# Two-layer decoder with recurrent mixing, attention, routed experts and quantised projection

A Trainium2 kernel in raw Bass, and a series of changes to it. Each change is traced through the code, then its result is given.

The kernel handles 32 sequences in groups of `GS = 4`. Each group is one block in which the five engines run their own instruction streams, ordered only by semaphores. In the stage of `h_tensor`, `h_scalar`, `h_vector` and `h_gpsimd`, 16 units of eight heads pass through PSUM: scores in banks 0 to 3, transposed probabilities in banks 4 and 5, weighted values in bank 6 and projections in bank 7. Two units make one `n`, four `n` make one of the two attentions, and `e_tensor` with `e_scalar` hands the normalised `x` of the first attention to the second as `xT`. `h_ring` counts DVE's reads of values and projections alternately, while `h_pv`, `h_wo`, `e_xtp` and `e_xt` count the matching steps on PE and ACT.

## The inputs

The reference program's inputs, by name, type and shape:

~~~text
x: float32 [32, 128, 128]
ctx_1024: float32 [32, 128, 128]
L0_attn_ddlerp_w: float32 [128, 128]
L0_attn_mix_r: float32 [128]
L0_attn_mix_k: float32 [128]
L0_attn_mix_v: float32 [128]
L0_attn_mix_g: float32 [128]
L0_attn_mix_w: float32 [128]
L0_attn_r_w: float32 [128, 128]
L0_attn_k_w: float32 [128, 128]
L0_attn_v_w: float32 [128, 128]
L0_attn_g_w: float32 [128, 128]
L0_attn_w_w: float32 [128, 128]
L0_attn_out_w: float32 [128, 128]
L0_attn_gn_weight: float32 [128]
L0_attn_gn_bias: float32 [128]
L0_xattn_wq_w: float32 [128, 1024]
L0_xattn_wq_b: float32 [1024]
L0_xattn_wk_w: float32 [128, 1024]
L0_xattn_wk_b: float32 [1024]
L0_xattn_wv_w: float32 [128, 1024]
L0_xattn_wv_b: float32 [1024]
L0_xattn_mk: float32 [1, 128, 1024]
L0_xattn_mv: float32 [1, 128, 1024]
L0_xattn_wo_w: float32 [1024, 128]
L0_xattn_wo_b: float32 [128]
L0_ffn_router_w: float32 [8, 128]
L0_ffn_w1: float32 [8, 512, 128]
L0_ffn_b1: float32 [8, 512]
L0_ffn_w2: float32 [8, 128, 512]
L0_ffn_b2: float32 [8, 128]
L1_attn_mask: int32 [2, 256]
L1_attn_Wq: float32 [128, 128]
L1_attn_Wk: float32 [128, 128]
L1_attn_Wv: float32 [128, 128]
L1_attn_gq: float32 [8]
L1_attn_bq: float32 [8]
L1_attn_gk: float32 [8]
L1_attn_bk: float32 [8]
L1_attn_Wo: float32 [128, 128]
L1_attn_bo: float32 [128]
L1_xattn_W_proj: float32 [128, 128]
L1_xattn_b_proj: float32 [128]
L1_ffn_weight: float32 [128, 128]
L1_ffn_bias: float32 [128]
L1_ffn_delta_w: float32 [128, 4]
L1_ffn_delta_act: float32 [1]
~~~

## The kernel

This version passes the check below. Parts that the changes do not touch are left out, as marked.

~~~python
from contextlib import ExitStack
import concourse.bass as bass
from concourse import mybir
F32 = mybir.dt.float32
F32R = mybir.dt.float32r
BF16 = mybir.dt.bfloat16
U32 = mybir.dt.uint32
I32 = mybir.dt.int32
ALU = mybir.AluOpType
ACT = mybir.ActivationFunctionType
AX = mybir.AxisListType
D = 128
T = 128
SEQS = 32
GS = 4
GROUPS = SEQS // GS
N = GS * T
H = 16
DH = D // H
DK = 64
MEM = 128
KEYS = T + MEM
E = 8
F = 512
FC = F // D
LN_EPS = 1e-5
GN_EPS = 0.00064
NEG = -1e30
EXP_MHALF = 0.6065306597126334
LN2 = 0.6931471805599453
ROUND = 1.5 * 2.0 ** 23
BLK = 32
NB = D // BLK
def bcast(ap, axis, n):
    shape = list(ap.shape)
    shape.insert(axis, n)
    return ap.unsqueeze(axis).to_broadcast(shape)
KEPT_SEMS = ("ld_a", "ld_b", "ld_m")
SEMS = (
# ... lines 40 to 42 left out
    "a_xn", "b_xn", "c_xn", "d_xn", "e_xn", "f_xn", "b_xtp", "c_xtp", "d_xtp", "e_xtp",
    "b_xt", "c_xh", "c_xl", "c_xt", "d_xt", "e_xt",
    "dve",
    "a_pe", "a_read", "a_th", "a_fac", "a_dif", "a_lerp", "a_dec", "a_kv", "a_scan", "a_o", "a_og", "a_x",
    "b_qp", "b_kp", "b_vp", "b_k", "b_v", "b_q", "b_x",
    "b_s", "b_max", "b_exp", "b_norm", "b_pt", "b_pts", "b_pv", "b_ot", "b_wo", "b_add",
    "c_lg", "c_th", "c_thin", "c_gate", "c_gtp", "c_gt", "c_b2", "c_w1", "c_h", "c_w2", "c_acc",
    "d_qkv", "d_sq", "d_qkn", "d_qkp", "d_q", "d_k", "vm_0", "d_vm", "e_vm",
    "h_km0", "h_km", "h_s", "h_max", "h_exp", "h_norm", "h_pt", "h_pts", "h_ptv", "h_pv", "h_ring", "h_wo",
    "f_xq", "f_tp", "f_t", "f_mm", "f_yb", "f_y",
)
def decoder(nc, d):
    ctx = ExitStack()
    with ctx:
        def sb(name, shape, dt=F32):
            return ctx.enter_context(nc.sbuf_tensor(name, shape, dt))
        S = {n: ctx.enter_context(nc.semaphore(n)) for n in SEMS}
        nums = [s.num for s in S.values()]
        for n in KEPT_SEMS:
            S[n] = ctx.enter_context(nc.semaphore(n))
        assert max(nums) - min(nums) == len(nums) - 1
        all_sems = range(min(nums), max(nums) + 1)
        P = ctx.enter_context(nc.psum_tensor("P", [128, 8, 512], F32))
        ident = sb("ident", [128, 128])
# ... lines 67 to 82 left out
        mv = sb("mv", [128, H * DK])
        wo = sb("wo", [128, 8, 128])
        rw = sb("rw", [128, E])
        w1h = sb("w1h", [128, E * FC, 128], F32R)
# ... lines 87 to 90 left out
        wD = sb("wD", [128, 3 * 128])
        wDo = sb("wDo", [128, 128])
        gbqk = sb("gbqk", [128, 4])
        wE = sb("wE", [128, 128])
        bias4 = sb("bias4", [128, 4, 128])
        wqT = sb("wqT", [128, 128])
# ... lines 97 to 114 left out
        QT, KT, V = big1, big2, big3
# ... lines 116 to 121 left out
        XS = sb("XS", [128, GS, T + 1])
        vm = sb("vm", [128, GS, 4, 128])
        pr = sb("pr", [128, 3, 1024])
        ptS = sb("ptS", [128, 2, 1024])
        oTh = sb("oTh", [128, 2, 128])
        oT = vm[:, :, :, :].rearrange("p b a n -> p (b a n)").rearrange("p (k c n) -> p k c n", k=2, c=8)
        nm = sb("nm", [128, 3, 8])
# ... lines 129 to 158 left out
        def link(eng, ins):
            dve_steps[0] += 1
            ins.then_inc(S["dve"], 1)
            eng.wait_ge(S["dve"], dve_steps[0])
        def quantise_parts(eng, dst, src, n, factor):
# ... lines 164 to 168 left out
            def scale():
# ... lines 170 to 173 left out
                if n == 1:
                    link(eng, nc.vector.tensor_tensor(sc, sc, factor, ALU.mult))
                else:
                    link(eng, nc.vector.tensor_scalar(sc, sc, factor, None, ALU.mult))
                link(eng, nc.vector.reciprocal(rc, sc))
            def scaled():
                link(eng, nc.vector.tensor_tensor(v[0], s, bcast(rc, 2, BLK), ALU.mult))
                link(eng, nc.vector.tensor_scalar(v[0], v[0], 6.0, -6.0, ALU.min, ALU.max))
                link(eng, nc.vector.tensor_scalar(v[1].bitcast(U32), v[0].bitcast(U32), 0x7FFFFFFF, None,
                                                  ALU.bitwise_and))
            def spacing():
                link(eng, nc.vector.tensor_scalar(v[1], v[1], 1.0, 4.0, ALU.max, ALU.min))
                link(eng, nc.vector.tensor_scalar(v[1].bitcast(U32), v[1].bitcast(U32), 0x7F800000, None,
                                                  ALU.bitwise_and))
                link(eng, nc.vector.scalar_tensor_tensor(out=v[2], in0=v[1], scalar=0.5 * ROUND, in1=v[0],
                                                         op0=ALU.mult, op1=ALU.add))
            def rounding():
                link(eng, nc.vector.scalar_tensor_tensor(out=v[0], in0=v[1], scalar=-0.5 * ROUND, in1=v[2],
                                                         op0=ALU.mult, op1=ALU.add))
                return nc.vector.tensor_tensor(o, v[0], bcast(sc, 2, BLK), ALU.mult)
            return scale, scaled, spacing, rounding
        def quantise(eng, dst, src, n, factor):
# ... lines 196 to 199 left out
            return rounding()
        def ln_heads(dve, s, seqs, src):
            k = s % 3
            for b in seqs:
                nc.vector.bn_stats(st[:, k, b, :], src[:, b, :]).then_inc(S["ln_st"], 1)
            for b in seqs:
                dve.wait_ge(S["ln_st"], GS * s + b + 1)
                nc.vector.bn_aggr(mvs[:, k, b, :], st[:, k, b, :]).then_inc(S["ln_mv"], 1)
            for b in seqs:
                dve.wait_ge(S["ln_mv"], GS * s + b + 1)
                nc.vector.tensor_scalar(ve[:, k, b:b + 1], mvs[:, k, b, 1:2], LN_EPS, None, ALU.add)\
                  .then_inc(S["ln_ve"], 1)
        def ln_pow(pool, s, seqs):
            for b in seqs:
                pool.wait_ge(S["ln_ve"], GS * s + b + 1)
                nc.gpsimd.tensor_tensor(rstd[:, s % 3, b:b + 1], ve[:, s % 3, b:b + 1], mhalf[:, b:b + 1], ALU.pow)\
                  .then_inc(S["ln_rs"], 1)
        def ln_tails(dve, s, seqs, src, dst, done):
            k = s % 3
            for b in seqs:
                dve.wait_ge(S["ln_rs"], GS * s + b + 1)
                nc.vector.tensor_scalar(dst[:, b, :], src[:, b, :], mvs[:, k, b, 0:1], rstd[:, k, b:b + 1],
                                        ALU.subtract, ALU.mult).then_inc(S[done], 1)
        ALL = range(GS)
        def layer_norm(dve, s, src, dst, done):
            ln_heads(dve, s, ALL, src)
            ln_tails(dve, s, ALL, src, dst, done)
        def inv_sqrt(dve, v, y, t):
# ... lines 228 to 250 left out
        def xn_transposes(pe, stage, bank):
            pe.wait_ge(S[stage + "_xn"], GS)
            for b in range(GS):
                m = nc.tensor.transpose(P[:, bank, b * T:(b + 1) * T], xn[:, b, :], ident[:, :])
            m.then_inc(S[stage + "_xtp"], 1)
        def xn_channel(act, stage, bank, dst):
            act.wait_ge(S[stage + "_xtp"], 1)
            nc.scalar.copy(dst, P[:, bank, :]).then_inc(S[stage + "_xt"], 1)
        def a_bank(u):
            return P[:, 7, :]
        def b3(t):
            return t.rearrange("p (b t) -> p b t", b=GS)
        def a_use(pe, u):
            pe.wait_ge(S["a_read"], u)
# ... lines 265 to 269 left out
        def a_tensor_dd(pe):
            pe.wait_ge(S["a_read"], 1)
            nc.tensor.matmul(a_bank(1), wA[:, 0, :], XS[:, :, 0:T], start=True, stop=True).then_inc(S["a_pe"], 1)
# ... lines 273 to 304 left out
        def a_got(act, u):
            act.wait_ge(S["a_pe"], u + 1)
        def a_scalar_norm(act):
            a_got(act, 0)
            nc.scalar.copy(XS[:, :, 1:T + 1], b3(a_bank(0))).then_inc(S["a_read"], 1)
# ... lines 310 to 314 left out
        def a_scalar_r(act):
            a_got(act, 2)
            nc.scalar.copy(aw[:, 2, :], a_bank(2)).then_inc(S["a_read"], 1)
        def a_scalar_v(act):
            a_got(act, 3)
            nc.scalar.copy(aw[:, 6, :], a_bank(3)).then_inc(S["a_read"], 1)
        def a_scalar_k(act):
            a_got(act, 4)
            nc.scalar.copy(aw[:, 0, :], a_bank(4)).then_inc(S["a_read"], 1)
        def a_scalar_w(act):
            a_got(act, 5)
            nc.scalar.activation(aw[:, 1, :], a_bank(5), ACT.Tanh, scale=0.5).then_inc(S["a_read"], 1)
        def a_scalar_g(act):
            a_got(act, 6)
            nc.scalar.activation(aw[:, 4, :], a_bank(6), ACT.Tanh, scale=0.5)
            nc.scalar.copy(aw[:, 5, :], a_bank(6)).then_inc(S["a_read"], 1)
        def a_scalar_o(act):
            a_got(act, 7)
            nc.scalar.copy(aw[:, 7, :], a_bank(7)).then_inc(S["a_read"], 1)
        def a_scalar_og(act):
            a_got(act, 8)
            nc.scalar.copy(aw[:, 5, :], a_bank(8)).then_inc(S["a_read"], 1)
# ... lines 337 to 354 left out
            def kv(j):
                pool.wait_ge(S[f"rep_v{j // 4}"], 16)
                nc.gpsimd.tensor_tensor(KV[:, j, :], KV[:, j, :], aw[:, 0, :], ALU.mult).then_inc(S["a_kv"], 1)
# ... lines 358 to 360 left out
        def vm_zero(pool):
            pool.wait_ge(S["b_wo"], GS)
            nc.gpsimd.memset(vm[:, :, :, :], 0.0).then_inc(S["vm_0"], 1)
        def a_vector_factor(dve):
            dve.wait_ge(S["a_th"], 1)
            nc.vector.tensor_scalar(aw[:, 4, :], aw[:, 1, :], -0.5, 0.5, ALU.mult, ALU.add).then_inc(S["a_fac"], 1)
# ... lines 367 to 386 left out
        def a_vector_silu(dve):
            dve.wait_ge(S["a_read"], 7)
            link(dve, nc.vector.tensor_scalar(aw[:, 4, :], aw[:, 4, :], 0.5, 0.5, ALU.mult, ALU.add))
            link(dve, nc.vector.tensor_tensor(aw[:, 5, :], aw[:, 5, :], aw[:, 4, :], ALU.mult))
        def a_vector_scan(dve, j):
            dve.wait_ge(S["a_kv"], j + 1)
            nc.vector.tensor_tensor_scan(KV[:, j, :], aw[:, 1, :], KV[:, j, :], 0.0, ALU.mult,
                                         ALU.add).then_inc(S["a_scan"], 1)
        def a_vector_sr(dve, j):
            dve.wait_ge(S["a_scan"], j + 1)
            dve.wait_ge(S[f"rep_r{j // 4}"], 16)
            link(dve, nc.vector.tensor_tensor(KV[:, j, :], KV[:, j, :], R8[:, j, :], ALU.mult))
        def a_vector_add(dve, j):
            m = nc.vector.tensor_tensor(aw[:, 3, :], KV[:, 0, :] if j == 1 else aw[:, 3, :], KV[:, j, :], ALU.add)
            if j == DH - 1:
                m.then_inc(S["a_o"], 1)
            else:
                link(dve, m)
        def a_vector_norm(dve):
# ... lines 406 to 413 left out
        def a_vector_out(dve):
            dve.wait_ge(S["a_pe"], 10)
            nc.vector.tensor_tensor(xin[:, :, :], xin[:, :, :], b3(a_bank(9)), ALU.add).then_inc(S["a_x"], 1)
        B_UNITS = 4 * GS
        LAG_PT, LAG_PV = 2, 3
        def q_bank(c):
            return c if c < 4 else 6 + c % 2
        def b_tensor_queries(pe, lo, hi, beside_c):
            for c in range(lo, hi):
                if c >= 6:
                    pe.wait_ge(S["b_q"], c - 1)
                elif c < 4 and beside_c:
                    pe.wait_ge(S["c_acc"], E + c)
                nc.tensor.matmul(P[:, q_bank(c), :], wq[:, c * 128:(c + 1) * 128], xTb, start=True, stop=True)\
                  .then_inc(S["b_qp"], 1)
        def b_tensor_keys(pe, lo, hi):
            for c in range(lo, hi):
                if c >= 2:
                    pe.wait_ge(S["b_k"], c - 1)
                else:
                    pe.wait_ge(S["b_q"], c + 7)
                nc.tensor.matmul(P[:, 6 + c % 2, :], wk[:, c * 128:(c + 1) * 128], ctP, start=True, stop=True)\
                  .then_inc(S["b_kp"], 1)
        VB = {0: 4, 1: 5, 2: 7, 3: 7, 4: 7, 5: 0, 6: 1, 7: 2}
        def b_tensor_values(pe, chunks, before=3):
            for c in chunks:
                if c == 3:
                    pe.wait_ge(S["b_k"], 8)
                elif c == 4:
                    pe.wait_ge(S["b_v"], before + 1)
                nc.tensor.matmul(P[:, VB[c], :], ctP[:, (c // 2) * T:(c // 2 + 1) * T],
                                 wv[:, (c % 2) * 512:(c % 2 + 1) * 512], start=True, stop=True)\
                  .then_inc(S["b_vp"], 1)
# ... lines 447 to 456 left out
        def b_vector_values(dve, chunks, before=3):
            for c in chunks:
                b, half = c // 2, c % 2
                dve.wait_ge(S["b_vp"], 1 + c if c < 3 else c - 2 + before)
                nc.vector.tensor_tensor(Vt[:, b, half * 512:(half + 1) * 512], P[:, VB[c], :],
                                        bv[:, half * 512:(half + 1) * 512], ALU.add).then_inc(S["b_v"], 1)
        def b_tensor(pe, prev, nxt):
            beside = {0: lambda: b_tensor_values(pe, (0,)), 1: lambda: b_tensor_values(pe, (1, 2))}
            if prev:
                beside.update({7: lambda: f_tensor_transposes(pe), 8: lambda: f_tensor_product(pe)})
            def a_start():
                if prev:
                    pe.wait_ge(S["f_y"], 1)
                else:
                    pe.wait_ge(S["b_v"], 3)
                a_tensor_norm(pe)
            if nxt:
                beside.update({10: a_start, 11: lambda: a_tensor_dd(pe), 13: lambda: a_tensor_mix(pe, 0),
                               14: lambda: a_tensor_mix(pe, 1), 16: lambda: a_tensor_mix(pe, 2)})
            def scores(i):
                b, c0 = i // 4, 2 * (i % 4)
                if i >= 2:
                    pe.wait_ge(S["b_exp"], i - 1)
                for cc in range(2):
                    for hh in range(2):
                        bank = P[:, 2 * (i % 2) + hh, :]
                        rows = slice(64 * hh, 64 * hh + 64)
                        q = QT[rows, c0 + cc, b * T:(b + 1) * T]
                        nc.tensor.matmul(bank[:, cc * KEYS:cc * KEYS + T], q, KT[rows, c0 + cc, b * T:(b + 1) * T],
                                         start=True, stop=True)
                        m = nc.tensor.matmul(bank[:, cc * KEYS + T:(cc + 1) * KEYS], q, mkT[rows, c0 + cc, :],
                                             start=True, stop=True)
                m.then_inc(S["b_s"], 1)
            def transposes(i):
                pe.wait_ge(S["b_norm"], i + 1)
                if i == 0:
                    pe.wait_ge(S["b_v"], 3)
                if i >= 1:
                    pe.wait_ge(S["b_pts"], i)
                for h in range(4):
                    for kb in range(2):
                        m = nc.tensor.transpose(P[:, 4 + kb, h * T:(h + 1) * T],
                                                pr[:, i % 3, h * KEYS + kb * T:h * KEYS + (kb + 1) * T],
                                                ident[:, :])
                m.then_inc(S["b_pt"], 1)
            out = P[:, 6, 0:256]
            def values(i):
                b, c0 = i // 4, 2 * (i % 4)
                if i >= 1:
                    pe.wait_ge(S["b_ot"], i)
                if i >= 4 and i % 4 == 0:
                    pe.wait_ge(S["b_add"], i // 4)
                pe.wait_ge(S["b_pts"], i + 1)
                for cc in range(2):
                    for kb in range(2):
                        for hh in range(2):
                            head = 2 * (c0 + cc) + hh
                            src = Vt[:, b, head * DK:(head + 1) * DK] if kb == 0 else mv[:, head * DK:(head + 1) * DK]
                            h = 2 * hh + cc
                            m = nc.tensor.matmul(out[64 * hh:64 * hh + 64, cc * T:(cc + 1) * T], src,
                                                 ptS[:, i % 2, (kb * 4 + h) * T:(kb * 4 + h + 1) * T],
                                                 start=(kb == 0), stop=(kb == 1))
                m.then_inc(S["b_pv"], 1)
            def project(b):
                pe.wait_ge(S["b_ot"], 4 * b + 4)
                for c in range(8):
                    m = nc.tensor.matmul(out[:, 0:128], oT[:, b % 2, c, :], wo[:, c, :],
                                         start=(c == 0), stop=(c == 7))
                m.then_inc(S["b_wo"], 1)
            for i in range(B_UNITS + LAG_PV):
                if i < B_UNITS:
                    scores(i)
                u = i - LAG_PV
                if u % 4 == 0 and u >= 4:
                    project(u // 4 - 1)
                if 0 <= i - LAG_PT < B_UNITS:
                    transposes(i - LAG_PT)
                if i >= LAG_PV:
                    values(u)
                if i in beside:
                    beside[i]()
            project(GS - 1)
            if nxt:
                a_tensor_mix(pe, 3)
        def b_scalar(act, prev, nxt):
# ... lines 542 to 544 left out
            if nxt:
                beside.update({10: lambda: a_scalar_norm(act), 11: lambda: a_scalar_dd(act),
                               13: lambda: a_scalar_r(act), 14: lambda: a_scalar_v(act),
                               16: lambda: a_scalar_k(act)})
            for i in range(B_UNITS + LAG_PV):
                if LAG_PT <= i < B_UNITS + LAG_PT:
                    u = i - LAG_PT
# ... lines 552 to 554 left out
                    nc.scalar.copy(ptS[:, u % 2, :], P[:, 4:6, :].rearrange("p a n -> p (a n)"))\
                      .then_inc(S["b_pts"], 1)
                if i >= LAG_PV:
                    u = i - LAG_PV
                    b, c0 = u // 4, 2 * (u % 4)
                    act.wait_ge(S["b_pv"], u + 1)
# ... lines 561 to 574 left out
        def b_vector(dve, s, prev, nxt):
# ... lines 576 to 584 left out
            def first_beside():
                b_vector_values(dve, (0,))
                if prev:
                    ln_heads(dve, s["F"], ALL, y)
            def second_beside():
                b_vector_values(dve, (1, 2))
                if nxt:
                    dve.wait_ge(S["in_x"], 16)
                    ln_heads(dve, s["A"], (0, 1), xin)
            def third_beside():
                if prev:
                    f_vector_norm(dve, s)
                if nxt:
                    ln_heads(dve, s["A"], (2, 3), xin)
            beside.update({0: first_beside, 1: second_beside, 2: third_beside})
            nc.vector.tensor_tensor(x[:, :, :], xin[:, :, :], bcast(bias4[:, 0, :], 1, GS), ALU.add)\
              .then_inc(S["b_x"], 1)
            dve.wait_ge(S["b_x"], 1)
            def row_max(i):
                dve.wait_ge(S["b_s"], i + 1)
                if i >= 3:
                    dve.wait_ge(S["b_exp"], i - 2)
                nc.vector.tensor_reduce(nm[:, i % 3, 0:4],
                                        P[:, 2 * (i % 2):2 * (i % 2) + 2, :].rearrange("p a (h k) -> p (a h) k", k=KEYS),
                                        AX.X, ALU.max, negate=True).then_inc(S["b_max"], 1)
            def normalise(i):
                dve.wait_ge(S["b_exp"], i + 1)
                link(dve, nc.vector.reciprocal(ri[:, i % 3, 0:4], rs[:, i % 3, 0:4]))
                for h in range(4):
                    t = pr[:, i % 3, h * KEYS:(h + 1) * KEYS]
                    m = nc.vector.tensor_scalar(t, t, ri[:, i % 3, h:h + 1], None, ALU.mult)
                m.then_inc(S["b_norm"], 1)
            def add_projected(b):
                dve.wait_ge(S["b_wo"], b + 1)
                nc.vector.tensor_tensor(x[:, b, :], x[:, b, :], P[:, 6, 0:128], ALU.add).then_inc(S["b_add"], 1)
                dve.wait_ge(S["b_add"], b + 1)
            for i in range(B_UNITS + LAG_PV):
                if i < B_UNITS:
                    row_max(i)
                if i >= 7 and i % 4 == 3:
                    add_projected(i // 4 - 1)
                if 1 <= i <= B_UNITS:
                    normalise(i - 1)
                if i >= 7 and i % 4 == 3:
                    ln_heads(dve, s["C"], [i // 4 - 1], x)
                if i >= 8 and i % 4 == 0:
                    ln_tails(dve, s["C"], [i // 4 - 2], x, xn, "c_xn")
                if i in beside:
                    beside[i]()
            add_projected(GS - 1)
            ln_heads(dve, s["C"], [GS - 1], x)
            ln_tails(dve, s["C"], [GS - 1], x, xn, "c_xn")
        def c_tensor(pe, nxt):
# ... lines 638 to 657 left out
            def down(e):
# ... lines 659 to 661 left out
                for b in range(GS):
                    bank = b if e == E - 1 else 4 + e % 2
                    for c in range(FC):
                        m = nc.tensor.matmul(P[:, bank, b * T:(b + 1) * T], hT[:, e % 2, c, b * T:(b + 1) * T],
                                             w2[:, e * FC + c, :], start=(c == 0), stop=(c == FC - 1))
                    if e == E - 1 or b == GS - 1:
                        m.then_inc(S["c_w2"], 1)
                    if nxt and e == E - 1 and b == 1:
                        xn_transposes(pe, "b", 7)
            xn_transposes(pe, "c", 4)
# ... lines 672 to 691 left out
            for e in range(3, E):
                up(e)
                if nxt and e == 5:
                    a_tensor_o(pe)
                if nxt and e == 7:
                    a_tensor_out(pe)
                down(e - 1)
                if nxt and e == 6:
                    a_tensor_og(pe)
            down(E - 1)
        def c_scalar(act, prev, nxt):
# ... lines 703 to 726 left out
            for e in range(3, E):
                hidden(e)
                if nxt and e == 5:
                    if prev:
                        act.wait_ge(S["st_out"], 16)
                    a_scalar_o(act)
                if nxt and e == 6:
                    a_scalar_og(act)
            if nxt:
                xn_channel(act, "b", 7, xTb)
        def c_vector(dve, s, nxt):
# ... lines 738 to 769 left out
            def scans(*rows):
                for j in rows:
                    a_vector_scan(dve, j)
# ... lines 773 to 794 left out
                scans(7)
                outputs(5, 6, 7)
            add(3)
            if nxt:
                a_vector_norm(dve)
            add(4)
            add(5)
            if nxt:
                a_vector_out(dve)
                dve.wait_ge(S["a_x"], 1)
                layer_norm(dve, s["B"], xin, xn, "b_xn")
            add(6)
            dve.wait_ge(S["c_acc"], E - 1)
            for b in range(GS):
                dve.wait_ge(S["c_w2"], E + b)
                nc.vector.scalar_tensor_tensor(out=x[:, b, :], in0=P[:, b, b * T:(b + 1) * T],
                                               scalar=gate[:, b, E - 1:E], in1=x[:, b, :],
                                               op0=ALU.mult, op1=ALU.add).then_inc(S["c_acc"], 1)
                dve.wait_ge(S["c_acc"], E + b)
                ln_heads(dve, s["D"], [b], x)
            if nxt:
                dve.wait_ge(S["b_xtp"], 1)
            ln_tails(dve, s["D"], ALL, x, xn, "d_xn")
        D_UNITS = 2 * GS
        H_UNITS = 2 * D_UNITS
        h_order = [(kind, n) for n in range(2 * GS) for kind in ("pv", "wo")]
        h_ring = {key: k for k, key in enumerate(h_order)}
        def h_tensor(pe, nxt):
            def scores(i):
                e, n, r = i // D_UNITS, i // 2, i % 2
                b = n % GS
                rows = slice(64 * r, 64 * r + 64)
                if r == 0:
                    if n == 0:
                        pe.wait_ge(S["h_km0"], 1)
                    else:
                        pe.wait_ge(S["h_km"], n)
                    if e == 1:
                        pe.wait_ge(S["e_xt"], b + 1)
                if i >= 2:
                    pe.wait_ge(S["h_exp"], i - 1)
                q = xT if e else qT
                for k in range(2):
                    nc.tensor.matmul(P[:, 2 * r + k, :], q[rows, b * T:(b + 1) * T],
                                     kM[rows, n % 2, 4 * k:4 * k + 4, :], start=True, stop=False)
                for k in range(2):
                    m = nc.tensor.matmul(P[:, 2 * r + k, :], identb[:, :], bcast(maskb[:, e, :], 1, 4),
                                         start=False, stop=True)
                m.then_inc(S["h_s"], 1)
            def transposes(i):
                pe.wait_ge(S["h_norm"], i + 1)
                if i >= 1:
                    pe.wait_ge(S["h_pts"], i)
                    if i % 2 == 1:
                        pe.wait_ge(S["h_ptv"], i // 2 + 1)
                for h in range(8):
                    m = nc.tensor.transpose(P[:, 4 + h // 4, (h % 4) * T:(h % 4 + 1) * T],
                                            pr[:, i % 3, h * T:(h + 1) * T], ident[:, :])
                m.then_inc(S["h_pt"], 1)
            def values(i):
                e, n, r = i // D_UNITS, i // 2, i % 2
                k0 = h_ring[("pv", n)]
                if r == 0:
                    if n > 0:
                        pe.wait_ge(S["h_ring"], k0 - 1)
                    if e:
                        pe.wait_ge(S["e_vm"], n % GS + 1)
                pe.wait_ge(S["h_pts"], i + 1)
                if i % 2 == 0:
                    pe.wait_ge(S["h_ptv"], i // 2 + 1)
                for j in range(4):
                    for k in range(2):
                        quad = 2 * r + k
                        m = nc.tensor.matmul(P[32 * quad:32 * quad + 32, 6, 0:T],
                                             vm[:, n % GS, quad, 32 * j:32 * j + 32],
                                             ptS[:, i % 2, (4 * k + j) * T:(4 * k + j + 1) * T],
                                             start=(j == 0), stop=(j == 3))
                m.then_inc(S["h_pv"], 1)
            def project(n):
                if n > 0:
                    pe.wait_ge(S["e_xt"], min(n, GS))
                elif nxt:
                    pe.wait_ge(S["b_v"], 5)
                pe.wait_ge(S["h_ring"], h_ring[("wo", n)])
                nc.tensor.matmul(P[:, 7, 0:T], oTh[:, n % 2, :], (wE if n >= GS else wDo)[:, :],
                                 start=True, stop=True).then_inc(S["h_wo"], 1)
            for i in range(H_UNITS + LAG_PV):
                if i < H_UNITS:
                    scores(i)
                if 0 <= i - LAG_PT < H_UNITS:
                    transposes(i - LAG_PT)
                e_tensor(pe, i)
                u = i - LAG_PV
                if u >= 0:
                    values(u)
                if u % 2 == 0 and u >= 2:
                    project(u // 2 - 1)
                if nxt and i < 2:
                    b_tensor_values(pe, (3 + i,))
                if i == LAG_PV - 1 and nxt:
                    pe.wait_ge(S["b_k"], 8)
                if nxt and i == H_UNITS:
                    pe.wait_ge(S["h_exp"], H_UNITS - 1)
                    b_tensor_values(pe, (5, 6))
            if nxt:
                pe.wait_ge(S["h_exp"], H_UNITS)
                b_tensor_values(pe, (7,))
            project(2 * GS - 1)
        def h_scalar(act):
            for i in range(H_UNITS + LAG_PT):
                if i >= LAG_PT:
                    u = i - LAG_PT
                    act.wait_ge(S["h_pt"], u + 1)
                    if u >= 2:
                        act.wait_ge(S["h_pv"], u - 1)
                    banks = P[:, 4:5 + u % 2, :].rearrange("p a n -> p (a n)")
                    nc.scalar.copy(ptS[:, u % 2, 0:banks.shape[1]], banks).then_inc(S["h_pts"], 1)
                if 7 <= i < 7 + 2 * GS and i % 2 == 1:
                    e_scalar(act, i // 2 - 3)
                if i < H_UNITS:
                    act.wait_ge(S["h_max"], i + 1)
                    for h in range(8):
                        e = nc.scalar.activation(pr[:, i % 3, h * T:(h + 1) * T],
                                                 P[:, 2 * (i % 2) + h // 4, (h % 4) * T:(h % 4 + 1) * T],
                                                 ACT.Exp, bias=nm[:, i % 3, h:h + 1],
                                                 accum_out=rs[:, i % 3, h:h + 1])
                    e.then_inc(S["h_exp"], 1)
        def h_vector(dve, s, nxt):
            def row_max(i):
                dve.wait_ge(S["h_s"], i + 1)
                if i >= 3:
                    dve.wait_ge(S["h_exp"], i - 2)
                nc.vector.tensor_reduce(nm[:, i % 3, :],
                                        P[:, 2 * (i % 2):2 * (i % 2) + 2, :].rearrange("p a (h k) -> p (a h) k", k=T),
                                        AX.X, ALU.max, negate=True).then_inc(S["h_max"], 1)
            def normalise(i):
                dve.wait_ge(S["h_exp"], i + 1)
                link(dve, nc.vector.reciprocal(ri[:, i % 3, :], rs[:, i % 3, :]))
                t = pr[:, i % 3, :].rearrange("p (h k) -> p h k", h=8)
                nc.vector.tensor_tensor(t, t, bcast(ri[:, i % 3, :], 2, T), ALU.mult).then_inc(S["h_norm"], 1)
            def copy_transposes(u):
                dve.wait_ge(S["h_pt"], u + 1)
                if u >= 2:
                    dve.wait_ge(S["h_pv"], u - 1)
                nc.vector.tensor_copy(ptS[:, u % 2, 512:1024], P[:, 5, :]).then_inc(S["h_ptv"], 1)
            def read_outputs(n):
                dve.wait_ge(S["h_pv"], 2 * n + 2)
                if n >= 2:
                    dve.wait_ge(S["h_wo"], n - 1)
                nc.vector.tensor_copy(oTh[:, n % 2, :], P[:, 6, 0:T]).then_inc(S["h_ring"], 1)
            def read_projected(n):
                b = n % GS
                dve.wait_ge(S["h_wo"], n + 1)
                nc.vector.tensor_tensor((y if n >= GS else x)[:, b, :], x[:, b, :], P[:, 7, 0:T], ALU.add)\
                  .then_inc(S["h_ring"], 1)
                if n < GS:
                    dve.wait_ge(S["h_ring"], h_ring[("wo", n)] + 1)
                    ln_heads(dve, s["E"], [b], x)
            def normalised(b):
                ln_tails(dve, s["E"], [b], x, xn, "e_xn")
                dve.wait_ge(S["e_xn"], b + 1)
                link(dve, nc.vector.tensor_tensor(x[:, b, :], x[:, b, :], bias4[:, 2, :], ALU.add))
            for i in range(H_UNITS + LAG_PV):
                if i < H_UNITS:
                    row_max(i)
                if LAG_PT <= i < H_UNITS + LAG_PT and i % 2 == 0:
                    copy_transposes(i - LAG_PT)
                if i >= LAG_PV and i % 2 == 0:
                    read_outputs(i // 2 - 2)
                if 1 <= i <= H_UNITS:
                    normalise(i - 1)
                if 6 <= i < 6 + 2 * GS and i % 2 == 0:
                    normalised(i // 2 - 3)
                if i >= 5 and i % 2 == 1:
                    read_projected(i // 2 - 2)
                if nxt and i < 2:
                    b_vector_values(dve, (3 + i,))
                if nxt and i == H_UNITS:
                    b_vector_values(dve, (5, 6))
            if nxt:
                b_vector_values(dve, (7,))
            read_projected(2 * GS - 1)
        def h_gpsimd(pool, s):
            def keys(n):
                if n >= 2:
                    pool.wait_ge(S["h_s"], 2 * n - 2)
                if n == GS:
                    pool.wait_ge(S["in_ctxT"], 16)
                if n == 1:
                    pool.wait_ge(S["d_k"], 1)
                spread_keys(nc.gpsimd, ctT if n >= GS else kTd, n).then_inc(S["h_km"], 1)
            def values(b):
                pool.wait_ge(S["h_pv"], 2 * b + 2)
                pool.wait_ge(S["in_ctx"], 16)
                v = ctk[:, b, :].rearrange("p (a c) -> p a c", a=4)
                for j in range(4):
                    m = nc.gpsimd.tensor_copy(vm[:, b, :, 40 * j:40 * j + 8], v[:, :, 8 * j:8 * j + 8])
                m.then_inc(S["e_vm"], 1)
            for n in (1, 2, 3):
                keys(n)
            for b in range(GS):
                values(b)
                ln_pow(pool, s["E"], [b])
                keys(GS + b)
        def spread_keys(engine, keys, n):
            b = n % GS
            return engine.tensor_tensor(kM[:, n % 2, :, :], bcast(keys[:, b * T:(b + 1) * T], 1, 8),
                                        bcast(mask8[:, :], 2, T), ALU.mult)
# ... lines 1003 to 1041 left out
            act.wait_ge(S["d_qkp"], 1)
            nc.scalar.activation(kTd, P[:, 5, :], ACT.Identity, bias=gbqk[:, 3:4], scale=gbqk[:, 2:3])\
              .then_inc(S["d_k"], 1)
            act.wait_ge(S["d_qkp"], 2)
            nc.scalar.activation(qT, P[:, 4, :], ACT.Identity, bias=gbqk[:, 1:2], scale=gbqk[:, 0:1])\
              .then_inc(S["d_q"], 1)
            if nxt:
                b_scalar_keys(act, 5, 8)
        def d_vector(dve):
            dve.wait_ge(S["d_xn"], GS)
            link(dve, nc.vector.tensor_tensor(x[:, :, :], x[:, :, :], bcast(bias4[:, 1, :], 1, GS), ALU.add))
            dve.wait_ge(S["d_sq"], 1)
            v3 = hn_v[:, :].rearrange("p (b g) -> p b g", b=GS)
            y3 = hn_y[:, :].rearrange("p (b g) -> p b g", b=GS)
            link(dve, nc.vector.tensor_reduce(v3, qkq.rearrange("p b (g c) -> p b g c", c=DH), AX.X, ALU.add))
            link(dve, nc.vector.tensor_scalar(hn_v[:, :], hn_v[:, :], 1.0 / DH, LN_EPS, ALU.mult, ALU.add))
            inv_sqrt(dve, hn_v[:, :], hn_y[:, :], hn_t[:, :])
            nc.vector.tensor_tensor(qkn.rearrange("p b (g c) -> p b g c", c=DH),
                                    P[:, 0:4, 0:256].rearrange("p b (g c) -> p b g c", c=DH),
                                    bcast(y3, 3, DH), ALU.mult).then_inc(S["d_qkn"], 1)
            dve.wait_ge(S["vm_0"], 1)
            v = P[:, 0:4, 256:384].rearrange("p b (a c) -> p b a c", a=4)
            for j in range(4):
                m = nc.vector.tensor_copy(vm[:, :, :, 40 * j:40 * j + 8], v[:, :, :, 8 * j:8 * j + 8])
            m.then_inc(S["d_vm"], 1)
            dve.wait_ge(S["d_k"], 1)
            spread_keys(nc.vector, kTd, 0).then_inc(S["h_km0"], 1)
        def e_tensor(pe, i):
            if 7 <= i < 7 + 2 * GS and i % 2 == 1:
                b = i // 2 - 3
                pe.wait_ge(S["e_xn"], b + 1)
                if b:
                    pe.wait_ge(S["e_xt"], b)
                nc.tensor.transpose(P[:, 7, b * T:(b + 1) * T], xn[:, b, :], ident[:, :]).then_inc(S["e_xtp"], 1)
        def e_scalar(act, b):
            act.wait_ge(S["e_xtp"], b + 1)
            nc.scalar.activation(xT[:, b * T:(b + 1) * T], P[:, 7, b * T:(b + 1) * T], ACT.Copy,
                                 scale=DH ** -0.5).then_inc(S["e_xt"], 1)
        def f_tensor_transposes(pe):
            pe.wait_ge(S["f_xq"], 1)
            for b in range(GS):
                m = nc.tensor.transpose(P[:, 7, b * T:(b + 1) * T], xf[:, b, :], ident[:, :])
            m.then_inc(S["f_tp"], 1)
        def f_tensor_product(pe):
            pe.wait_ge(S["f_t"], 1)
            for b in range(GS):
                m = nc.tensor.matmul(P[:, 7, b * T:(b + 1) * T], xfT[:, b * T:(b + 1) * T], wqT[:, :],
                                     start=True, stop=True)
            m.then_inc(S["f_mm"], 1)
        def f_scalar(act):
            act.wait_ge(S["f_tp"], 1)
            nc.scalar.copy(xfT, P[:, 7, :]).then_inc(S["f_t"], 1)
        def f_vector_norm(dve, s):
            ln_tails(dve, s["F"], ALL, y, xf, "f_xn")
            dve.wait_ge(S["f_xn"], GS)
        def f_gpsimd_bias(pool):
            pool.wait_ge(S["f_xn"], GS)
            nc.gpsimd.tensor_tensor(y, y, bcast(bias4[:, 3, :], 1, GS), ALU.add).then_inc(S["f_yb"], 1)
        def f_vector_out(dve):
            dve.wait_ge(S["f_mm"], 1)
            dve.wait_ge(S["f_yb"], 1)
            nc.vector.tensor_tensor(y, y, P[:, 7, :].rearrange("p (b n) -> p b n", b=GS), ALU.add)\
              .then_inc(S["f_y"], 1)
        def f_store(sp, rows):
            sp.wait_ge(S["f_y"], 1)
            sp.dma_start(d["out"][rows].rearrange("b t c -> t b c"), y).then_inc(S["st_out"], 16)
# ... lines 1108 to 1114 left out
        loads_b = [
            (wk, d["wk"]), (wq, d["wq"]), (wv, d["wv"]), (bv, bcast(d["bv"], 0, 128)),
            (mkT, d["mkT"].rearrange("(c p) m -> p c m", p=128)),
            (mv, d["mv"]), (wo, d["wo"].rearrange("(c p) n -> p c n", p=128)),
            (bias4, bcast(d["bias4"], 0, 128)), (mask8, d["mask8"]), (tri8, bcast(d["tri8"], 0, 128)),
            (rw, d["rwT"]), (wDo, d["wDo"]), (gbqk, d["gbqk"].rearrange("m c -> c m")), (wE, d["wE"]),
        ]
        loads_m = [
# ... lines 1123 to 1125 left out
        def load(eng, loads, sem):
            with nc.allow_non_contiguous_dma(reason="weights, once"):
                for dst, src in loads:
                    eng.dma_start(dst[tuple(slice(None) for _ in dst.shape)], src).then_inc(S[sem], 16)
# ... lines 1130 to 1236 left out
        def group(g, prev, nxt):
            dve_steps[0] = 0
            s = {n: k for k, n in enumerate(("F" if prev else "") + ("ACBDE" if nxt else "CDE"))}
            with nc.Block() as block:
                @block.sync
# ... lines 1242 to 1263 left out
                def _(pool):
# ... lines 1265 to 1267 left out
                    if nxt:
# ... lines 1269 to 1271 left out
                        ln_pow(pool, s["C"], [1, 2, 3])
                    else:
                        ln_pow(pool, s["C"], ALL)
                    if nxt:
# ... lines 1276 to 1305 left out
        with nc.Block() as block:
            @block.sync
            def _(sp):
                f_store(sp, slice(SEQS - GS, SEQS))
                sp.wait_ge(S["st_out"], 16)
            @block.gpsimd
            def _(pool):
                ln_pow(pool, 0, ALL)
                f_gpsimd_bias(pool)
            @block.tensor
            def _(pe):
                f_tensor_transposes(pe)
                f_tensor_product(pe)
            @block.scalar
            def _(act):
                f_scalar(act)
            @block.vector
            def _(dve):
                ln_heads(dve, 0, ALL, y)
                f_vector_norm(dve, {"F": 0})
                quantise(dve, xf, xf, GS, sfac[:, 4:5]).then_inc(S["f_xq"], 1)
                f_vector_out(dve)
def kernel(**inputs):
# ... lines 1329 to 1334 left out
    def tr(a):
        return _np.ascontiguousarray(_np.swapaxes(a, -1, -2))
# ... lines 1337 to 1339 left out
    arrays = {
# ... lines 1341 to 1348 left out
        "bqk": _np.stack([i["L0_xattn_wq_b"], i["L0_xattn_wk_b"]]), "bv": i["L0_xattn_wv_b"],
        "mkT": tr(i["L0_xattn_mk"][0]), "mv": i["L0_xattn_mv"][0], "wo": i["L0_xattn_wo_w"],
        "rwT": tr(i["L0_ffn_router_w"]),
        "w1T": tr(i["L0_ffn_w1"].reshape(E * F, D)), "b1": i["L0_ffn_b1"].reshape(E * F),
        "w2T": tr(i["L0_ffn_w2"]).reshape(E * F, D), "b2": i["L0_ffn_b2"],
        "wD": _np.concatenate([tr(i["L1_attn_W" + n]) for n in "qkv"], axis=1), "wDo": tr(i["L1_attn_Wo"]),
        "gbqk": _np.stack([_np.tile(i["L1_attn_" + n], H) for n in ("gq", "bq", "gk", "bk")]),
        "wE": tr(i["L1_xattn_W_proj"]),
        "bias4": _np.stack([i["L0_xattn_wo_b"], i["L1_attn_bo"], i["L1_xattn_b_proj"], i["L1_ffn_bias"]]),
        "wf": i["L1_ffn_weight"], "delta_w": i["L1_ffn_delta_w"], "delta_act": i["L1_ffn_delta_act"],
# ... lines 1359 to 1361 left out
    for name, a in arrays.items():
        a = _np.ascontiguousarray(a)
        feeds["in_" + name] = a
        d[name] = nc.dram_tensor("in_" + name, a.shape, _mybir.dt.from_np(a.dtype), kind="ExternalInput").ap()
    d["out"] = nc.dram_tensor("out", i["x"].shape, F32, kind="ExternalOutput").ap()
    for name in ("scr_r", "scr_v"):
        d[name] = nc.dram_tensor(name, (128, N), F32, kind="Internal").ap()
# ... lines 1369 to 1372 left out
~~~

## The check

Each version is built for the chip and then run in the instruction-level simulator with its race detector on. The run must end, and the outputs must be finite and agree with the reference within bounds. A version can fail by a data race (a PSUM bank conflict among them), a semaphore race, a deadlock, NaN or inf, wrong values, a read of memory that it has not written, or a refusal by the build. The simulator fills memory that was never written with NaN and refuses most reads of bytes that still belong to an earlier tile.

## Change 1, to the kernel above

~~~diff
--- before.py
+++ after.py
@@ -819,6 +819,7 @@
         H_UNITS = 2 * D_UNITS
         h_order = [(kind, n) for n in range(2 * GS) for kind in ("pv", "wo")]
         h_ring = {key: k for k, key in enumerate(h_order)}
+        h_bank = P[:, 6, 0:T]
         def h_tensor(pe, nxt):
             def scores(i):
                 e, n, r = i // D_UNITS, i // 2, i % 2
@@ -856,7 +857,7 @@
                 k0 = h_ring[("pv", n)]
                 if r == 0:
                     if n > 0:
-                        pe.wait_ge(S["h_ring"], k0 - 1)
+                        pe.wait_ge(S["h_ring"], k0)
                     if e:
                         pe.wait_ge(S["e_vm"], n % GS + 1)
                 pe.wait_ge(S["h_pts"], i + 1)
@@ -865,30 +866,26 @@
                 for j in range(4):
                     for k in range(2):
                         quad = 2 * r + k
-                        m = nc.tensor.matmul(P[32 * quad:32 * quad + 32, 6, 0:T],
+                        m = nc.tensor.matmul(h_bank[32 * quad:32 * quad + 32, :],
                                              vm[:, n % GS, quad, 32 * j:32 * j + 32],
                                              ptS[:, i % 2, (4 * k + j) * T:(4 * k + j + 1) * T],
                                              start=(j == 0), stop=(j == 3))
                 m.then_inc(S["h_pv"], 1)
             def project(n):
-                if n > 0:
-                    pe.wait_ge(S["e_xt"], min(n, GS))
-                elif nxt:
-                    pe.wait_ge(S["b_v"], 5)
                 pe.wait_ge(S["h_ring"], h_ring[("wo", n)])
-                nc.tensor.matmul(P[:, 7, 0:T], oTh[:, n % 2, :], (wE if n >= GS else wDo)[:, :],
+                nc.tensor.matmul(h_bank, oTh[:, n % 2, :], (wE if n >= GS else wDo)[:, :],
                                  start=True, stop=True).then_inc(S["h_wo"], 1)
             for i in range(H_UNITS + LAG_PV):
                 if i < H_UNITS:
                     scores(i)
+                u = i - LAG_PV
+                if u % 2 == 0 and u >= 2:
+                    project(u // 2 - 1)
                 if 0 <= i - LAG_PT < H_UNITS:
                     transposes(i - LAG_PT)
-                e_tensor(pe, i)
-                u = i - LAG_PV
-                if u >= 0:
+                if i >= LAG_PV:
                     values(u)
-                if u % 2 == 0 and u >= 2:
-                    project(u // 2 - 1)
+                e_tensor(pe, i, nxt)
                 if nxt and i < 2:
                     b_tensor_values(pe, (3 + i,))
                 if i == LAG_PV - 1 and nxt:
@@ -909,8 +906,6 @@
                         act.wait_ge(S["h_pv"], u - 1)
                     banks = P[:, 4:5 + u % 2, :].rearrange("p a n -> p (a n)")
                     nc.scalar.copy(ptS[:, u % 2, 0:banks.shape[1]], banks).then_inc(S["h_pts"], 1)
-                if 7 <= i < 7 + 2 * GS and i % 2 == 1:
-                    e_scalar(act, i // 2 - 3)
                 if i < H_UNITS:
                     act.wait_ge(S["h_max"], i + 1)
                     for h in range(8):
@@ -919,6 +914,8 @@
                                                  ACT.Exp, bias=nm[:, i % 3, h:h + 1],
                                                  accum_out=rs[:, i % 3, h:h + 1])
                     e.then_inc(S["h_exp"], 1)
+                if 6 <= i < 6 + 2 * GS and i % 2 == 0:
+                    e_scalar(act, i // 2 - 3)
         def h_vector(dve, s, nxt):
             def row_max(i):
                 dve.wait_ge(S["h_s"], i + 1)
@@ -941,32 +938,34 @@
                 dve.wait_ge(S["h_pv"], 2 * n + 2)
                 if n >= 2:
                     dve.wait_ge(S["h_wo"], n - 1)
-                nc.vector.tensor_copy(oTh[:, n % 2, :], P[:, 6, 0:T]).then_inc(S["h_ring"], 1)
+                nc.vector.tensor_copy(oTh[:, n % 2, :], h_bank).then_inc(S["h_ring"], 1)
             def read_projected(n):
                 b = n % GS
                 dve.wait_ge(S["h_wo"], n + 1)
-                nc.vector.tensor_tensor((y if n >= GS else x)[:, b, :], x[:, b, :], P[:, 7, 0:T], ALU.add)\
+                nc.vector.tensor_tensor((y if n >= GS else x)[:, b, :], x[:, b, :], h_bank, ALU.add)\
                   .then_inc(S["h_ring"], 1)
-                if n < GS:
-                    dve.wait_ge(S["h_ring"], h_ring[("wo", n)] + 1)
-                    ln_heads(dve, s["E"], [b], x)
+            def statistics(b):
+                dve.wait_ge(S["h_ring"], h_ring[("wo", b)] + 1)
+                ln_heads(dve, s["E"], [b], x)
             def normalised(b):
                 ln_tails(dve, s["E"], [b], x, xn, "e_xn")
                 dve.wait_ge(S["e_xn"], b + 1)
                 link(dve, nc.vector.tensor_tensor(x[:, b, :], x[:, b, :], bias4[:, 2, :], ALU.add))
             for i in range(H_UNITS + LAG_PV):
+                if 6 <= i < 6 + 2 * GS and i % 2 == 0:
+                    normalised(i // 2 - 3)
+                if i >= 5 and i % 2 == 1:
+                    read_projected(i // 2 - 2)
                 if i < H_UNITS:
                     row_max(i)
                 if LAG_PT <= i < H_UNITS + LAG_PT and i % 2 == 0:
                     copy_transposes(i - LAG_PT)
+                if 5 <= i < 5 + 2 * GS and i % 2 == 1:
+                    statistics(i // 2 - 2)
                 if i >= LAG_PV and i % 2 == 0:
                     read_outputs(i // 2 - 2)
                 if 1 <= i <= H_UNITS:
                     normalise(i - 1)
-                if 6 <= i < 6 + 2 * GS and i % 2 == 0:
-                    normalised(i // 2 - 3)
-                if i >= 5 and i % 2 == 1:
-                    read_projected(i // 2 - 2)
                 if nxt and i < 2:
                     b_vector_values(dve, (3 + i,))
                 if nxt and i == H_UNITS:
@@ -1066,12 +1065,14 @@
             m.then_inc(S["d_vm"], 1)
             dve.wait_ge(S["d_k"], 1)
             spread_keys(nc.vector, kTd, 0).then_inc(S["h_km0"], 1)
-        def e_tensor(pe, i):
-            if 7 <= i < 7 + 2 * GS and i % 2 == 1:
+        def e_tensor(pe, i, nxt):
+            if 6 <= i < 6 + 2 * GS and i % 2 == 0:
                 b = i // 2 - 3
                 pe.wait_ge(S["e_xn"], b + 1)
                 if b:
                     pe.wait_ge(S["e_xt"], b)
+                elif nxt:
+                    pe.wait_ge(S["b_v"], 5)
                 nc.tensor.transpose(P[:, 7, b * T:(b + 1) * T], xn[:, b, :], ident[:, :]).then_inc(S["e_xtp"], 1)
         def e_scalar(act, b):
             act.wait_ge(S["e_xtp"], b + 1)
~~~

The change moves the output of `project` from bank 7 into bank 6 as `h_bank`, and reorders `project`, `e_tensor`, `e_scalar` and the `h_vector` steps to suit. Two things are to be checked: whether the moved `e_tensor`, `e_scalar` and `normalised` can each reach their waits without a cycle, and whether `h_ring` orders every write of `h_bank` after the read of its previous contents.

For part b, `normalised(b)` heads DVE's `i` = 2b + 6, `e_tensor` ends PE's and `e_scalar` ends ACT's. `normalised(b)` needs `ln_rs`. Pool raises it after `h_s` 2b + 4 and `h_pv` 2b + 2, reached by PE's `i` = 2b + 4, and after `statistics(b)` in DVE's `i` = 2b + 5. `e_tensor` needs `e_xn` b + 1 and `e_xt` b, given in ACT's `i` = 2b + 4; part 0 needs `b_v` 5 instead, from DVE's `i` = 1. ACT's exponentials before `e_scalar` need only `scores` and `row_max` of the same `i`, and `scores(2b + 8)` awaits `e_xt` two iterations later. Every wait points backwards.

In `h_bank`, `read_outputs(n)` makes `h_ring` 2n + 1, which `project(n)` awaits. `read_projected(n)` makes 2n + 2, which `values(2n + 2)` awaits as `k0`. DVE alternates these readers from `i` = 4, so each count names one read. `values(2n + 1)` fills the other two quadrants behind `values(2n)`; matmuls complete in program order (the Trainium skill, TensorE page), so `h_pv` 2n + 2 covers both.

Verdict: it passes the check.

Result: the version passed the check.

## Change 2, to the kernel above

~~~diff
--- before.py
+++ after.py
@@ -955,6 +955,10 @@
                 dve.wait_ge(S["e_xn"], b + 1)
                 link(dve, nc.vector.tensor_tensor(x[:, b, :], x[:, b, :], bias4[:, 2, :], ALU.add))
             for i in range(H_UNITS + LAG_PV):
+                if 6 <= i < 6 + 2 * GS and i % 2 == 0:
+                    normalised(i // 2 - 3)
+                if i >= 5 and i % 2 == 1:
+                    read_projected(i // 2 - 2)
                 if i < H_UNITS:
                     row_max(i)
                 if LAG_PT <= i < H_UNITS + LAG_PT and i % 2 == 0:
~~~

The change calls `normalised` and `read_projected` at the head of each `h_vector` iteration and keeps the existing calls at its end. Two things are to be checked: whether each `h_ring` value still stands for the read that `h_order` assigns to it, and whether `x[:, b, :]` receives the projection and `bias4[:, 2, :]` exactly once each.

`h_order` alternates `pv` and `wo`, so `h_ring` 2n + 1 stands for `read_outputs(n)` and 2n + 2 for `read_projected(n)`. `read_outputs(0)` makes it 1 at DVE's `i` = 4. At `i` = 5 the new call of `read_projected(0)` makes it 2 and the kept call makes it 3, a count that belongs to `read_outputs(1)` at `i` = 6. `values(4)` and `project(1)` both wait for 3 at PE's `i` = 7.

Both calls at `i` = 5 pass `dve.wait_ge(S["h_wo"], n + 1)` at 1, so `x[:, 0, :]` receives the projection twice; `normalised(0)` likewise adds the bias twice at `i` = 6. Each call then waits for `h_ring` 2 before `ln_heads`. After the second addition that count is already there, so `nc.vector.bn_stats` reads `x[:, 0, :]` with no wait on the write directly in front of it. The `link` in `normalise(4)` precedes that write. The Trainium skill's VectorE page says such a read can see stale data. This race comes first: PE's `i` = 7 needs `h_norm` 6 from DVE's `i` = 6.

Verdict: it fails with a data race.

Result: the version failed with a data race.

~~~text
RaceCondition: Single-core race (core 0)
READ(x) without proper synchronization with prior op WRITE(x) which is DVE instruction #448, but this READ is only synchronized with DVE instructions through #446.
Prior Instruction I-3235 : DVE TensorTensor wait:S[h_wo]>=1 out=[dt.float32@x_set:[[512, 128], [1, 128]]] in=[dt.float32@x_set:[[512, 128], [1, 128]], dt.float32@P_set+3584:[[4096, 128], [1, 128]]] op=AluOpType.add  update:S[h_ring]++1
Current Instruction I-3237 : DVE BNStats wait:S[h_ring]>=2 out=[dt.float32@st_set+24:[[72, 128], [1, 6]]] in=[dt.float32@x_set:[[512, 128], [1, 128]]]  update:S[ln_st]++1
~~~

## Change 3, on top of change 1

~~~diff
--- before.py
+++ after.py
@@ -857,7 +857,7 @@
                 k0 = h_ring[("pv", n)]
                 if r == 0:
                     if n > 0:
-                        pe.wait_ge(S["h_ring"], k0)
+                        pe.wait_ge(S["h_ring"], k0 - 1)
                     if e:
                         pe.wait_ge(S["e_vm"], n % GS + 1)
                 pe.wait_ge(S["h_pts"], i + 1)
@@ -866,7 +866,7 @@
                 for j in range(4):
                     for k in range(2):
                         quad = 2 * r + k
-                        m = nc.tensor.matmul(h_bank[32 * quad:32 * quad + 32, :],
+                        m = nc.tensor.matmul(P[32 * quad:32 * quad + 32, 6, 0:T],
                                              vm[:, n % GS, quad, 32 * j:32 * j + 32],
                                              ptS[:, i % 2, (4 * k + j) * T:(4 * k + j + 1) * T],
                                              start=(j == 0), stop=(j == 3))
~~~

The change lowers the `h_ring` wait in `values` from `k0` to `k0 - 1` and writes the matmul's destination as a slice of `P` instead of `h_bank`. Two things are to be checked: whether the slice names the same partitions and columns that `read_outputs` reads, and whether `read_projected(n - 1)` has finished with bank 6 before `values` for `n` writes it.

`h_bank` is `P[:, 6, 0:T]`, so its rows `32 * quad:32 * quad + 32` are the partitions, bank and columns of `P[32 * quad:32 * quad + 32, 6, 0:T]`. With `quad = 2 * r + k`, unit 2n fills partitions 0 to 63 and unit 2n + 1 fills 64 to 127. `read_outputs(n)` takes all 128 after `h_pv` 2n + 2. The new spelling moves no byte.

`k0 - 1` is 2n - 1, the count made by `read_outputs(n - 1)`; `read_projected(n - 1)` makes 2n. At PE's `i` = 5, `project(0)` waits for `h_ring` 1 and writes bank 6, `transposes(3)` follows, and `values(2)` waits for the same 1. Its other waits are `h_pts` 3 and `h_ptv` 2, and `transposes(3)` needed `h_norm` 4; DVE gives its share of these by `i` = 4. `read_projected(0)` opens DVE's `i` = 5 and waits only for `h_wo` 1, which `project(0)` raises.

PE's matmuls of `values(2)` and DVE's read of `h_bank` thus meet in bank 6, partitions 0 to 63, unordered. They can collide, and `start=(j == 0)` can replace the projection there before it is read.

Verdict: it fails with a data race.

Result: the version failed with a data race.

~~~text
PsumBankConflict: PSUM bank conflict (core 0): DVE READ(P) and the earlier PE WRITE(P) both use PSUM bank 6, partitions 0-31, and nothing orders them: the earlier instruction is PE instruction #851 and engine DVE is only synchronized with PE instructions through #838. Two engines may not access one 2048-byte PSUM bank within the same 32-partition quadrant at the same time, reads included and whether or not their bytes overlap (here partitions 0-31 on PE and 0-127 on DVE): the bank is one single-ported RAM per partition and the hardware does not arbitrate. On trn2 the NEFF runs to completion and NRT reports TRAINIUM_NC_ERROR_TYPE_PSUM_COLLISION (NRT_EXEC_COMPLETED_WITH_ERR, code 1004), a colliding read can return corrupted data and a colliding Activation or DVE write is mostly dropped; measured for every pairing of a PE write, an Activation read or write and a DVE read or write in one block, clean across quadrants and across banks. Order the two with a semaphore wait, or put them on different banks. (neuron-cc's scheduler fences such pairs, in a pass concourse does not run; Tile serializes the accesses to each PSUM bank.)
[cut]
~~~

## Change 4, on top of change 1

~~~diff
--- before.py
+++ after.py
@@ -872,8 +872,12 @@
                                              start=(j == 0), stop=(j == 3))
                 m.then_inc(S["h_pv"], 1)
             def project(n):
+                if n > 0:
+                    pe.wait_ge(S["e_xt"], min(n, GS))
+                elif nxt:
+                    pe.wait_ge(S["b_v"], 5)
                 pe.wait_ge(S["h_ring"], h_ring[("wo", n)])
-                nc.tensor.matmul(h_bank, oTh[:, n % 2, :], (wE if n >= GS else wDo)[:, :],
+                nc.tensor.matmul(P[:, 7, 0:T], oTh[:, n % 2, :], (wE if n >= GS else wDo)[:, :],
                                  start=True, stop=True).then_inc(S["h_wo"], 1)
             for i in range(H_UNITS + LAG_PV):
                 if i < H_UNITS:
~~~

The change makes `project` write `P[:, 7, 0:T]` instead of `h_bank` and puts waits on `e_xt` and `b_v` in front of it. Two things are to be checked: whether `read_projected` reads the bank that `project` writes, and whether the `e_xt` waits keep `project` and the transposes of `e_tensor` from overwriting each other's unread data in bank 7.

`project(n)` puts its product into `P[:, 7, 0:T]` and raises `h_wo`. `read_projected(n)` waits for `h_wo` n + 1 and then adds `h_bank`, which is `P[:, 6, 0:T]`. The last writers there are `values(2n)` and `values(2n + 1)`, since `values(2n + 2)` waits for `h_ring` 2n + 2, raised by this very read. DVE therefore adds the weighted values, features on partitions and tokens on columns, never multiplied by `wDo` or `wE`.

In bank 7, `e_tensor` writes part b at PE's `i` = 2b + 6 and `e_scalar` reads it at the end of ACT's `i` = 2b + 6. `project(b + 1)` at `i` = 2b + 7 waits for `e_xt` b + 1, so the part has been read. `project(0)` at `i` = 5 waits for `b_v` 5, reached at DVE's `i` = 1. Nothing collides and no wait closes a circle.

No step of these loops reads a product of `project` from bank 7, and `e_tensor` overwrites that of `project(0)`. All eight projections are lost: `x` for n below 4 and `y` from n = 4 on receive finite but wrong sums.

Verdict: it gives wrong values.

Result: the version gave wrong values.

~~~text
output 0 (32, 128, 128): relative error 5.569e-01 (under 2e-2 is asked for); farthest at (4, 108, 109): -4.480816841125488 for 1.05381178855896
~~~

## Change 5, on top of change 1

~~~diff
--- before.py
+++ after.py
@@ -960,12 +960,14 @@
                     row_max(i)
                 if LAG_PT <= i < H_UNITS + LAG_PT and i % 2 == 0:
                     copy_transposes(i - LAG_PT)
-                if 5 <= i < 5 + 2 * GS and i % 2 == 1:
-                    statistics(i // 2 - 2)
                 if i >= LAG_PV and i % 2 == 0:
                     read_outputs(i // 2 - 2)
                 if 1 <= i <= H_UNITS:
                     normalise(i - 1)
+                if 6 <= i < 6 + 2 * GS and i % 2 == 0:
+                    normalised(i // 2 - 3)
+                if i >= 5 and i % 2 == 1:
+                    read_projected(i // 2 - 2)
                 if nxt and i < 2:
                     b_vector_values(dve, (3 + i,))
                 if nxt and i == H_UNITS:
~~~

The change removes the call of `statistics` from the `h_vector` loop and adds calls of `normalised` and `read_projected` after `normalise`, beside those at the loop's head. Two things are to be checked: whether `x[:, b, :]` receives each projection exactly once, with `h_ring` counting accordingly, and whether `ln_heads` for `s["E"]` still raises `ln_ve` as far as `ln_pow` waits for.

At DVE's `i` = 5, `read_projected(0)` runs at the head and again after `normalise(4)`. Each call adds `h_bank` to `x[:, 0, :]`; the first makes `h_ring` 2 and the second 3, the count that `h_order` gives to `read_outputs(1)`. On PE, `values(2)` waits for `k0` = 2, so the first call releases it to write partitions 0 to 63 of bank 6. The second call waits only for `h_wo` 1, raised by `project(0)` before `values(2)`. Between the two calls DVE waits for `h_s` 6 and `h_exp` 5, which stand for `scores(5)` and the exponentials of unit 4; neither waits for `values(2)`.

The second read of `h_bank` and the matmuls of `values(2)` are unordered in the same bank and quadrants, where two engines collide.

`ln_heads` for `s["E"]` is called only in `statistics`, now never run. `ln_ve` stays at `GS * s["E"]`, `ln_pow` waits for one more, and `normalised(0)` at DVE's `i` = 6 waits for `ln_rs`. That would halt the engines, but the bank race at `i` = 5 is met first.

Verdict: it fails with a data race.

Result: the version failed with a data race.

~~~text
PsumBankConflict: PSUM bank conflict (core 0): DVE READ(P) and the earlier PE WRITE(P) both use PSUM bank 6, partitions 0-31, and nothing orders them: the earlier instruction is PE instruction #853 and engine DVE is only synchronized with PE instructions through #838. Two engines may not access one 2048-byte PSUM bank within the same 32-partition quadrant at the same time, reads included and whether or not their bytes overlap (here partitions 0-31 on PE and 0-127 on DVE): the bank is one single-ported RAM per partition and the hardware does not arbitrate. On trn2 the NEFF runs to completion and NRT reports TRAINIUM_NC_ERROR_TYPE_PSUM_COLLISION (NRT_EXEC_COMPLETED_WITH_ERR, code 1004), a colliding read can return corrupted data and a colliding Activation or DVE write is mostly dropped; measured for every pairing of a PE write, an Activation read or write and a DVE read or write in one block, clean across quadrants and across banks. Order the two with a semaphore wait, or put them on different banks. (neuron-cc's scheduler fences such pairs, in a pass concourse does not run; Tile serializes the accesses to each PSUM bank.)
[cut]
~~~
